# A change to a kernel

A Trainium2 kernel in Tile for eight cores. Each change is traced through the code before it is run; then its result is given, and at the end why.

## The inputs

From the reference program:

~~~python
kernel_name = 'mk_xattn_ffn_d1_seqx_r2_866993'
~~~

The reference program's inputs, by name, type and shape, before any split over the cores:

~~~text
x: bfloat16 [8, 512, 512]
ctx_1024: bfloat16 [8, 77, 512]
L0_xattn_Wq: bfloat16 [512, 512]
L0_xattn_bq: bfloat16 [512]
L0_xattn_Wk: bfloat16 [512, 512]
L0_xattn_bk: bfloat16 [512]
L0_xattn_Wv: bfloat16 [512, 512]
L0_xattn_bv: bfloat16 [512]
L0_ffn_W_qkv: bfloat16 [512, 1536]
L0_ffn_b_qkv: bfloat16 [1536]
L0_ffn_W_gate: bfloat16 [512, 8]
L0_ffn_b_gate: bfloat16 [8]
L0_ffn_W_experts: bfloat16 [8, 512, 512]
L0_ffn_b_experts: bfloat16 [8, 512]
~~~

## The kernel

This version passes the check below.

~~~python
import concourse.bass as bass
from concourse import mybir
from concourse.libnrt import (
    PhysicalAddress,
    get_dma_mask_from_physical,
    logical_to_physical_core_id,
)
from concourse.masks import make_identity
BF = mybir.dt.bfloat16
F32 = mybir.dt.float32
ACT = mybir.ActivationFunctionType
OP = mybir.AluOpType
AX = mybir.AxisListType
ENG = mybir.EngineType
GROUP = [list(range(8))]
CORES = ("core_a", "core_b", "hbm")
D, S, E, H, NE = 512, 512, 77, 16, 8
EPS = 1e-5
def input_shard_spec():
    return {"x": (CORES, None, None), "ctx_1024": (CORES, None, None), "L0_xattn_Wk": (CORES, None)}
BOUND = 60.0
def fallback(tc, nc, psum, wk, att, q2T, k2T, vaug, blk, ident, scale):
    qm = wk.tile([128, 128], BF, name="fqm", bufs=1)
    mx = wk.tile([128, 1], F32, name="fmx", bufs=1)
    pr = wk.tile([128, S], BF, name="fpr", bufs=1)
    pT = wk.tile([128, 4, 128], BF, name="fpT", bufs=1)
    ri = wk.tile([128, 1], F32, name="fri", bufs=1)
    with tc.For_i(0, 4, 1) as qt, tc.For_i(0, 4, 1) as g:
        for j in range(4):
            sc = psum.tile([128, S], F32, name="fsc", tag="sc")
            tp = psum.tile([128, 4, 128], BF, name="ftp", tag="po0")
            po = psum.tile([128, 33], F32, name="fpo", tag="po1")
            nc.vector.tensor_scalar(qm[:], q2T[:, bass.ds(g, 1), bass.ds(qt * 128, 128)].squeeze(1), blk[:, j : j + 1], None, OP.mult)
            nc.tensor.matmul(sc[:], qm[:], k2T[:, bass.ds(g, 1), :].squeeze(1), start=True, stop=True)
            nc.vector.tensor_reduce(mx[:], sc[:], axis=AX.X, op=OP.max)
            nc.vector.tensor_scalar(mx[:], mx[:], -scale, None, OP.mult)
            nc.scalar.activation(pr[:], sc[:], ACT.Exp, bias=mx[:], scale=scale)
            for kt in range(4):
                nc.tensor.transpose(tp[:, kt, :], pr[:, kt * 128 : (kt + 1) * 128], ident[:])
            nc.vector.tensor_copy(pT[:], tp[:])
            for kt in range(4):
                nc.tensor.matmul(
                    po[:], pT[:, kt, :], vaug[:, kt, bass.ds(g * 4 + j, 1), :].squeeze(1), start=(kt == 0), stop=(kt == 3)
                )
            nc.vector.reciprocal(ri[:], po[:, 32:33])
            nc.vector.tensor_scalar(
                att[:, bass.ds(qt, 1), bass.ds(g * 128 + j * 32, 32)].squeeze(1), po[:, 0:32], ri[:], None, OP.mult
            )
def kernel(tc, ins, outs):
    nc = tc.nc
    out = outs[0]
    x_d = ins["x"][0]
    ext_d = ins["ctx_1024"][0]
    def wt(ap):
        return ap.rearrange("(t p) f -> p t f", p=128)
    with (
        tc.sbuf_pool(name="const", bufs=1) as cst,
        tc.sbuf_pool(name="wts", bufs=1) as wp,
        tc.sbuf_pool(name="act", bufs=1) as ap_,
        tc.sbuf_pool(name="work", bufs=2) as wk,
        tc.sbuf_pool(name="es", bufs=3) as esp,
    ):
        x = ap_.tile([128, 4, D], BF, name="x")
        xr = wt(x_d)
        wq = wp.tile([128, 4, D], BF, name="wq")
        wks = wp.tile([64, D], BF, name="wks")
        ext = wp.tile([E, D], BF, name="ext")
        wv = wp.tile([128, 4, D], BF, name="wv")
        wqkv = wp.tile([128, 4, 3 * D], BF, name="wqkv")
        wg = wp.tile([128, 4, NE], BF, name="wg")
        we = wp.tile([128, NE, 4, D], BF, name="we")
        rows = wp.tile([12, 128], BF, name="rows")
        bvb = cst.tile([128, D], BF, name="bvb")
        bv2b = cst.tile([128, D], BF, name="bv2b")
        bgb = cst.tile([128, NE], BF, name="bgb")
        bex = cst.tile([NE, D], BF, name="bex")
        ident = cst.tile([128, 128], BF, name="ident")
        make_identity(nc, ident[:])
        nc.gpsimd.dma_start(out=rows[0:4, :], in_=ins["L0_xattn_bq"][:].rearrange("(a b) -> a b", b=128))
        wq_d = wt(ins["L0_xattn_Wq"][:, :])
        nc.sync.dma_start(out=wks[:], in_=ins["L0_xattn_Wk"][:, :])
        nc.scalar.dma_start(out=wq[:, 0, :], in_=wq_d[:, 0, :])
        for a in range(1, 4):
            nc.sync.dma_start(out=wq[:, a, :], in_=wq_d[:, a, :])
        for t in range(4):
            nc.sync.dma_start(out=x[:, t, :], in_=xr[:, t, :])
        nc.gpsimd.dma_start(out=rows[4:12, :], in_=ins["L0_ffn_b_qkv"][0 : 2 * D].rearrange("(a b) -> a b", b=128))
        nc.sync.dma_start(out=ext[:], in_=ext_d)
        nc.sync.dma_start(out=wv[:], in_=wt(ins["L0_xattn_Wv"][:, :]))
        zt = cst.tile([128, S], BF, name="zt")
        nc.vector.memset(zt[:], 0.0)
        negh = cst.tile([128, 4], F32, name="negh")
        nc.vector.memset(negh[:], -0.5)
        iota8 = cst.tile([128, NE], F32, name="iota8")
        nc.gpsimd.iota(iota8[:], pattern=[[1, NE]], base=0, channel_multiplier=0, allow_small_or_imprecise_dtypes=True)
        blk = cst.tile([128, 4], F32, name="blk")
        nc.gpsimd.memset(blk[:], 1.0)
        nc.gpsimd.affine_select(
            out=blk[:], in_=blk[:], pattern=[[-32, 4]], base=0, channel_multiplier=1, compare_op=OP.is_ge, fill=0.0
        )
        nc.gpsimd.affine_select(
            out=blk[:], in_=blk[:], pattern=[[32, 4]], base=31, channel_multiplier=-1, compare_op=OP.is_ge, fill=0.0
        )
        ones = cst.tile([128, 1], F32, name="ones")
        nc.gpsimd.memset(ones[:], 1.0)
        oneb = cst.tile([128, 1], BF, name="oneb")
        nc.gpsimd.memset(oneb[:], 1.0)
        mine = wp.tile([128, 5, 64], BF, name="mine")
        nc.gpsimd.memset(mine[:, 4, :], 0.0)
        every = wp.tile([128, 5, 8, 64], BF, name="every")
        vaug = ap_.tile([128, 4, H, 33], BF, name="vaug")
        nc.gpsimd.memset(vaug[:, :, :, 32:33], 1.0)
        dmy = cst.tile([128, 1], F32, name="dmy")
        xb = ap_.tile([128, 4, D], BF, name="xb", tag="xb")
        x1 = ap_.tile([128, 4, D], BF, name="x1")
        h = ap_.tile([128, 4, D], BF, name="h", tag="h")
        hT = ap_.tile([128, 4, S], BF, name="hT")
        h2 = ap_.tile([128, 4, D], BF, name="h2")
        h2T = ap_.tile([128, 4, S], BF, name="h2T")
        x1b = ap_.tile([128, 4, D], BF, name="x1b", tag="xb")
        att = ap_.tile([128, 4, D], BF, name="att", tag="vtok")
        q2T = ap_.tile([128, 4, S], BF, name="q2T", tag="qT")
        k2T = ap_.tile([128, 4, S], BF, name="k2T", tag="h")
        hs = ap_.tile([128, NE, 4, S], BF, name="hs", tag="hs")
        cb = ap_.tile([128, NE, S], BF, name="cb")
        cT = wk.tile([NE, 4, 128], BF, name="cT", bufs=1)
        flag = wk.tile([1, 1], mybir.dt.int32, name="flag", bufs=1)
        with tc.manual_schedule(engines={ENG.PE, ENG.Activation, ENG.DVE, ENG.Pool, ENG.SP}):
            with tc.psum_pool(name="psA", bufs=1) as psA:
                def tpt():
                    return psA.tile([128, 4, 128], BF, name="tp", tag="tp", bufs=2)
                def mmt():
                    return psA.tile([128, S], F32, name="mm", tag="mm", bufs=4)
                nc.scalar.activation(dmy[:], zt[:, 0:1], ACT.Exp)
                st = wk.tile([128, 4, 6], F32, name="st", bufs=1)
                mv = wk.tile([128, 4, 2], F32, name="mv", bufs=1)
                sd = wk.tile([128, 4], F32, name="sd", bufs=1)
                rs = wk.tile([128, 4], F32, name="rs", bufs=1)
                extT = wp.tile([128, 4, E], BF, name="extT")
                bT = cst.tile([128, 12], F32, name="bT")
                bqT = cst.tile([128, 4], BF, name="bqT")
                def bn(t):
                    nc.vector.bn_stats(st[:, t, :], x[:, t, :])
                def agg(t):
                    nc.vector.bn_aggr(mv[:, t, :], st[:, t, :])
                def rstd1(q):
                    nc.vector.tensor_scalar(sd[:, q], mv[:, q, 1], EPS, None, OP.add)
                    rstd(q)
                def rstd(q):
                    nc.gpsimd.tensor_tensor(rs[:, q], sd[:, q], negh[:, q], OP.pow)
                xs = wk.tile([128, 4], F32, name="xs", bufs=1)
                sq = wk.tile([128, 4], F32, name="sq", bufs=1)
                def sum3():
                    jk = wk.tile([128, D], BF, name="jk")
                    nc.scalar.activation(jk[:], x[:, 3, :], ACT.Copy, accum_out=xs[:, 3:4])
                def sq3():
                    jk = wk.tile([128, D], BF, name="jk")
                    nc.scalar.activation(
                        jk[:], x[:, 3, :], ACT.Square, bias=xs[:, 3:4], scale=-float(D), accum_out=sq[:, 3:4]
                    )
                def var3():
                    nc.vector.tensor_scalar(sd[:, 2:3], mv[:, 2, 1:2], EPS, None, OP.add)
                    nc.vector.tensor_scalar(mv[:, 3, 0:1], xs[:, 3:4], 1.0 / D, None, OP.mult)
                    nc.vector.tensor_scalar(sd[:, 3:4], sq[:, 3:4], 1.0 / D**3, EPS, OP.mult, OP.add)
                def norm(t):
                    nc.vector.tensor_scalar(
                        h[:, t, :], x[:, t, :], mv[:, t, 0:1], rs[:, t : t + 1], OP.subtract, OP.mult
                    )
                def warm(n, wu=None):
                    if wu is None:
                        wu = mmt()
                    for _ in range(n):
                        nc.tensor.matmul(wu[:], zt[:, :128], zt[:], start=True, stop=True)
                    return wu
                def transp(src, dstT, t, dve=False):
                    tp = tpt()
                    for c in range(4):
                        nc.tensor.transpose(tp[:, c, :], src[:, t, c * 128 : (c + 1) * 128], ident[:])
                    (nc.vector.tensor_copy if dve else nc.scalar.copy)(dstT[:, :, t * 128 : (t + 1) * 128], tp[:])
                warm(5)
                wqT = ap_.tile([128, 4, D], BF, name="wqT", tag="vtok")
                wkT = wp.tile([128, 4, 64], BF, name="wkT")
                vext = wk.tile([E, D], BF, name="vext", bufs=1)
                def wk_tr():
                    tp = tpt()
                    for hh in range(4):
                        nc.tensor.transpose(tp[:, hh, :64], wks[:, hh * 128 : (hh + 1) * 128], ident[:64, :64])
                    nc.scalar.copy(wkT[:], tp[:, :, :64])
                def wq_tr(a, dve=False):
                    tp = psA.tile([128, 4, 128], BF, name="tpm", tag="mm", bufs=4)
                    for hh in range(4):
                        nc.tensor.transpose(tp[:, hh, :], wq[:, a, hh * 128 : (hh + 1) * 128], ident[:])
                    (nc.vector.tensor_copy if dve else nc.scalar.copy)(wqT[:, :, a * 128 : (a + 1) * 128], tp[:])
                def v_tok(t, dve=False):
                    pv = mmt()
                    for a in range(4):
                        nc.tensor.matmul(
                            pv[:], hT[:, a, t * 128 : (t + 1) * 128], wv[:, a, :], start=(a == 0), stop=(a == 3)
                        )
                    (nc.vector.tensor_copy if dve else nc.scalar.copy)(vtok[:, t, :], pv[:])
                wk_tr()
                wq_tr(0)
                wq_tr(1, True)
                wq_tr(2)
                bn(0)
                agg(0)
                rstd1(slice(0, 1))
                wq_tr(3)
                tpb = psA.tile([128, 12], BF, name="tpb", tag="ss", bufs=2)
                nc.tensor.transpose(tpb[:, 0:4], rows[0:4, :], ident[:4, :4])
                nc.scalar.copy(bqT[:], tpb[:, 0:4])
                pb_ = psA.tile([1, 64], F32, name="pb_", tag="ss", bufs=2)
                for hh in range(4):
                    nc.tensor.matmul(pb_[:], bqT[:, hh : hh + 1], wkT[:, hh, :], start=(hh == 0), stop=(hh == 3))
                nc.scalar.copy(mine[0:1, 4, :], pb_[:])
                pm_ = psA.tile([128, 4, 64], F32, name="pm_", tag="ss", bufs=2)
                for a in range(4):
                    for hh in range(4):
                        nc.tensor.matmul(
                            pm_[:, a, :], wqT[:, hh, a * 128 : (a + 1) * 128], wkT[:, hh, :],
                            start=(hh == 0), stop=(hh == 3),
                        )
                nc.scalar.copy(mine[:, 0:4, :], pm_[:])
                vtok = ap_.tile([128, 4, D], BF, name="vtok", tag="vtok")
                with tc.collective(replica_groups=GROUP, shared_outs=[every[:]], sems=1) as cc0:
                    cc0.remote_dma_broadcast_einops(every[:], mine[:], remote_sem=cc0.sems[0], repeat="R p a j -> S p a R j")
                    bn(1)
                    agg(1)
                    rstd1(slice(1, 2))
                    norm(0)
                    warm(3)
                    sum3()
                    transp(h, hT, 0)
                    bn(2)
                    sq3()
                    agg(2)
                    norm(1)
                    tp = tpt()
                    for a in range(4):
                        nc.tensor.transpose(tp[:, a, :E], ext[:, a * 128 : (a + 1) * 128], ident[:E, :E])
                    nc.scalar.copy(extT[:], tp[:, :, :E])
                    v_tok(0)
                    transp(h, hT, 1, dve=True)
                    var3()
                    rstd(slice(2, 4))
                    norm(2)
                    norm(3)
                    tpb2 = psA.tile([128, 12], BF, name="tpb2", tag="ss", bufs=2)
                    nc.tensor.transpose(tpb2[:], rows[:], ident[:12, :12])
                    nc.scalar.copy(bT[:], tpb2[:])
                    pe_ = mmt()
                    for a in range(4):
                        nc.tensor.matmul(pe_[:E, :], extT[:, a, :], wv[:, a, :], start=(a == 0), stop=(a == 3))
                    nc.scalar.copy(vext[:], pe_[:E, :])
                    cc0.wait_inc(cc0.sems[0], 16, acquire=[every[:]])
                pbt = psA.tile([128, 4], F32, name="pbt", tag="ss", bufs=2)
                for c in range(4):
                    nc.tensor.matmul(
                        pbt[:, c : c + 1], every[0:1, 4, 2 * c : 2 * c + 2, :].rearrange("p r j -> p (r j)"), oneb[0:1, :], start=True, stop=True
                    )
                bpT = wk.tile([128, 4], F32, name="bpT", bufs=1)
                nc.vector.tensor_copy(bpT[:], pbt[:])
                fence = nc.dram_tensor("fence", [128, 4], F32)
                nc.sync.dma_start(out=fence[:, :], in_=bpT[:])
                nc.sync.dma_start(out=bvb[:], in_=ins["L0_xattn_bv"][:].partition_broadcast(128))
                wqkv_d = wt(ins["L0_ffn_W_qkv"][:, :])
                for j in (2, 1, 0):
                    nc.sync.dma_start(out=wqkv[:, :, j * D : (j + 1) * D], in_=wqkv_d[:, :, j * D : (j + 1) * D])
                nc.sync.dma_start(out=wg[:], in_=wt(ins["L0_ffn_W_gate"][:, :]))
                nc.sync.dma_start(out=bgb[:], in_=ins["L0_ffn_b_gate"][:].partition_broadcast(128))
                nc.sync.dma_start(out=bv2b[:], in_=ins["L0_ffn_b_qkv"][2 * D : 3 * D].partition_broadcast(128))
                nc.sync.dma_start(out=bex[:], in_=ins["L0_ffn_b_experts"][:, :])
                for e in range(NE):
                    nc.sync.dma_start(out=we[:, e], in_=wt(ins["L0_ffn_W_experts"][e]))
                pT = ap_.tile([128, 4, S], BF, name="pT", tag="qT")
                prod = ap_.tile([128, 4, S], BF, name="prod", tag="hs")
                def p_mm(c, i):
                    q = slice(256 * i, 256 * i + 256)
                    pp = mmt()
                    for a in range(4):
                        nc.tensor.matmul(
                            pp[:, :256], every[:, a, 2 * c : 2 * c + 2, :].rearrange("p r j -> p (r j)"), hT[:, a, q],
                            start=(a == 0), stop=(a == 3),
                        )
                    nc.scalar.activation(pT[:, c, q], pp[:, :256], ACT.Identity, bias=bpT[:, c : c + 1])
                    nc.vector.tensor_tensor(prod[:, c, q], pT[:, c, q], hT[:, c, q], OP.mult)
                nm = wk.tile([128, 4], F32, name="nm", bufs=1)
                ee = wk.tile([128, 4, E + 1], BF, name="ee", bufs=1)
                ssum = wk.tile([128, 4], F32, name="ssum", bufs=1)
                rr = wk.tile([128, 4], F32, name="rr", bufs=1)
                dg = wk.tile([128, 4, 128], BF, name="dg", bufs=1)
                eT = wk.tile([E, 4, 128], BF, name="eT", bufs=1)
                def s_mm(i):
                    ps = psA.tile([128, 2, E + 1], F32, name="ps_s", tag="ss", bufs=2)
                    for u in range(2):
                        q = slice((2 * i + u) * 128, (2 * i + u + 1) * 128)
                        for c in range(4):
                            nc.tensor.matmul(ps[:, u, :E], pT[:, c, q], extT[:, c, :], start=(c == 0), stop=(c == 3))
                    for u in range(2):
                        q = slice((2 * i + u) * 128, (2 * i + u + 1) * 128)
                        for c in range(4):
                            nc.tensor.matmul(
                                ps[:, u, E : E + 1], prod[:, c, q], oneb[:], start=(c == 0), stop=(c == 3)
                            )
                    nc.vector.tensor_reduce(nm[:, 2 * i : 2 * i + 2], ps[:], axis=AX.X, op=OP.max, negate=True)
                    return ps
                def exps(i, ps):
                    for u in range(2):
                        t = 2 * i + u
                        nc.scalar.activation(
                            ee[:, t, :], ps[:, u, :], ACT.Exp, bias=nm[:, t : t + 1], accum_out=ssum[:, t : t + 1]
                        )
                def e_tr(i, dve):
                    tp = tpt()
                    for t in (2 * i, 2 * i + 1):
                        nc.tensor.transpose(tp[:E, t % 2, :], ee[:, t, :E], ident[:])
                    (nc.vector.tensor_copy if dve else nc.scalar.copy)(eT[:, 2 * i : 2 * i + 2, :], tp[:E, 0:2, :])
                    for t in (2 * i, 2 * i + 1):
                        nc.vector.tensor_scalar(dg[:, t, :], ident[:], ee[:, t, E : E + 1], None, OP.mult)
                    nc.vector.reciprocal(rr[:, 2 * i : 2 * i + 2], ssum[:, 2 * i : 2 * i + 2])
                for t in range(4):
                    nc.gpsimd.tensor_tensor(xb[:, t, :], x[:, t, :], bvb[:], OP.add)
                p_mm(0, 0)
                transp(h, hT, 2)
                transp(h, hT, 3, dve=True)
                for c in range(1, 4):
                    p_mm(c, 0)
                p_mm(0, 1)
                p_mm(1, 1)
                ps0 = s_mm(0)
                p_mm(2, 1)
                exps(0, ps0)
                p_mm(3, 1)
                v_tok(1)
                e_tr(0, True)
                ps1 = s_mm(1)
                exps(1, ps1)
                lg = wk.tile([128, 4, NE], F32, name="lg", bufs=1)
                def x1_mm(t, px=None):
                    if px is None:
                        px = mmt()
                    nc.tensor.matmul(px[:], dg[:, t, :], vtok[:, t, :], start=True, stop=False)
                    nc.tensor.matmul(px[:], eT[:, t, :], vext[:], start=False, stop=True)
                    return px
                def x1_ev(t, px):
                    nc.vector.scalar_tensor_tensor(
                        x1[:, t, :], px[:], rr[:, t : t + 1], xb[:, t, :], OP.mult, OP.add,
                        accum_out=xs[:, t : t + 1],
                    )
                def x1_stat(t):
                    jk = wk.tile([128, D], BF, name="jk")
                    nc.scalar.activation(
                        jk[:], x1[:, t, :], ACT.Square, bias=xs[:, t : t + 1], scale=-float(D), accum_out=sq[:, t : t + 1]
                    )
                def x1_var(i):
                    q = slice(2 * i, 2 * i + 2)
                    nc.vector.tensor_scalar(sd[:, q], sq[:, q], 1.0 / D**3, EPS, OP.mult, OP.add)
                    rstd(q)
                    nc.vector.tensor_scalar(xs[:, q], xs[:, q], -1.0 / D, None, OP.mult)
                def x1_norm(t):
                    nc.vector.tensor_scalar(
                        h2[:, t, :], x1[:, t, :], xs[:, t : t + 1], rs[:, t : t + 1], OP.add, OP.mult
                    )
                def x1_bn(t):
                    nc.vector.bn_stats(st[:, t, :], x1[:, t, :])
                def x1_bn_norm(t):
                    nc.vector.tensor_scalar(
                        h2[:, t, :], x1[:, t, :], mv[:, t, 0:1], rs[:, t : t + 1], OP.subtract, OP.mult
                    )
                def gate_mm(i):
                    pg = psA.tile([128, 2, NE], F32, name="pg", tag="ss", bufs=2)
                    for t in (2 * i, 2 * i + 1):
                        for a in range(4):
                            nc.tensor.matmul(
                                pg[:, t % 2, :], h2T[:, a, t * 128 : (t + 1) * 128], wg[:, a, :],
                                start=(a == 0), stop=(a == 3),
                            )
                    return pg
                def gate_ev(i, pg):
                    nc.vector.tensor_tensor(
                        lg[:, 2 * i : 2 * i + 2, :], pg[:], bgb[:].unsqueeze(1).to_broadcast([128, 2, NE]), OP.add
                    )
                def v_ops(pool, t, eng):
                    cell = {}
                    def mm(a):
                        if a == 0:
                            cell["pv"] = pool.tile(
                                [128, D], F32, name="pv2", tag="mm" if pool is psA else "pm", bufs=4 if pool is psA else 2
                            )
                        nc.tensor.matmul(
                            cell["pv"][:], h2T[:, a, t * 128 : (t + 1) * 128], wqkv[:, a, 2 * D :],
                            start=(a == 0), stop=(a == 3),
                        )
                        if a == 3:
                            src = cell["pv"][:].rearrange("p (h d) -> p h d", d=32)
                            if eng is nc.scalar:
                                eng.copy(vaug[:, t, :, 0:32], src)
                            else:
                                eng.tensor_copy(vaug[:, t, :, 0:32], src)
                    return [(lambda a=a: mm(a)) for a in range(4)]
                mq = wk.tile([128, 2, 4], F32, name="mq", bufs=1)
                def qk_ops(pool, c, j, lo=0, hi=S):
                    cell = {}
                    def mm(a):
                        if a == 0:
                            cell["pq"] = pool.tile(
                                [128, S], F32, name="pq2", tag="mm" if pool is psA else "pm", bufs=4 if pool is psA else 2
                            )
                        pq = cell["pq"]
                        nc.tensor.matmul(
                            pq[:, lo:hi], wqkv[:, a, j * D + c * 128 : j * D + (c + 1) * 128], h2T[:, a, lo:hi],
                            start=(a == 0), stop=(a == 3),
                        )
                        if a == 3 and pool is not psA:
                            qk_ev(c, j, pq, lo, hi)
                    return cell, [(lambda a=a: mm(a)) for a in range(4)]
                def qk_ev_act(c, j, pq, lo, hi):
                    nc.scalar.activation(
                        (q2T, k2T)[j][:, c, lo:hi], pq[:, lo:hi], ACT.Identity, bias=bT[:, 4 + 4 * j + c : 5 + 4 * j + c]
                    )
                def qk_ev(c, j, pq, lo, hi):
                    nc.vector.tensor_scalar(
                        (q2T, k2T)[j][:, c, lo:hi], pq[:, lo:hi], bT[:, 4 + 4 * j + c : 5 + 4 * j + c], None, OP.add
                    )
                def qk_abs(c, j):
                    nc.vector.tensor_reduce(
                        mq[:, j, c : c + 1], (q2T, k2T)[j][:, c, :], axis=AX.X, op=OP.max, apply_absolute_value=True
                    )
                px = [x1_mm(0), x1_mm(1)]
                x1_ev(0, px[0])
                x1_stat(0)
                x1_ev(1, px[1])
                x1_stat(1)
                v_tok(2)
                e_tr(1, True)
                v_tok(3)
                px += [x1_mm(2), x1_mm(3)]
                x1_var(0)
                x1_norm(0)
                x1_norm(1)
                x1_ev(2, px[2])
                x1_ev(3, px[3])
                transp(h2, h2T, 0)
                x1_stat(2)
                x1_stat(3)
                transp(h2, h2T, 1, dve=True)
                for f in v_ops(psA, 0, nc.vector):
                    f()
                x1_var(1)
                for j in (1, 0):
                    cell, fs = qk_ops(psA, 0, j, 0, 256)
                    for f in fs:
                        f()
                    qk_ev_act(0, j, cell["pq"], 0, 256)
                x1_norm(2)
                x1_norm(3)
                vf = v_ops(psA, 1, nc.vector)
                for f in vf[:3]:
                    f()
                transp(h2, h2T, 2)
                transp(h2, h2T, 3, dve=True)
                vf[3]()
                cell, fs = qk_ops(psA, 0, 0, 256, 512)
                for f in fs:
                    f()
                qk_ev_act(0, 0, cell["pq"], 256, 512)
                pg0 = gate_mm(0)
                pg1 = gate_mm(1)
                gate_ev(0, pg0)
                gate_ev(1, pg1)
                for t in range(4):
                    nc.gpsimd.tensor_tensor(x1b[:, t, :], x1[:, t, :], bv2b[:], OP.add)
            m8 = wk.tile([128, 4, NE], F32, name="m8", bufs=1)
            i8 = wk.tile([128, 4, NE], mybir.dt.uint32, name="i8", bufs=1)
            i8f = wk.tile([128, 4, 2], F32, name="i8f", bufs=1)
            ge = wk.tile([128, 4, NE], F32, name="ge", bufs=1)
            gs = wk.tile([128, 4], F32, name="gs", bufs=1)
            k0 = wk.tile([128, 4, NE], F32, name="k0", bufs=1)
            k1 = wk.tile([128, 4, NE], F32, name="k1", bufs=1)
            comb = wk.tile([128, 4, NE], BF, name="comb", bufs=1)
            def gate_top():
                for t in range(4):
                    nc.vector.max(m8[:, t, :], lg[:, t, :])
                nc.vector.tensor_tensor(ge[:], lg[:], m8[:, :, 0:1].to_broadcast([128, 4, NE]), OP.subtract)
                for t in range(4):
                    nc.vector.max_index(i8[:, t, :], m8[:, t, :], lg[:, t, :])
                nc.vector.tensor_copy(i8f[:], i8[:, :, 0:2])
                iob = iota8[:].unsqueeze(1).to_broadcast([128, 4, NE])
                nc.vector.tensor_tensor(k0[:], iob, i8f[:, :, 0:1].to_broadcast([128, 4, NE]), OP.is_equal)
                nc.vector.tensor_tensor(k1[:], iob, i8f[:, :, 1:2].to_broadcast([128, 4, NE]), OP.is_equal)
                nc.vector.tensor_tensor(k0[:], k0[:], k1[:], OP.add)
            def gate_exp():
                nc.scalar.activation(ge[:], ge[:], ACT.Exp)
            def gate_comb():
                nc.vector.tensor_reduce(gs[:], ge[:], axis=AX.X, op=OP.add)
                nc.vector.reciprocal(gs[:], gs[:])
                nc.vector.tensor_tensor(k0[:], k0[:], ge[:], OP.mult)
                nc.vector.tensor_tensor(comb[:], k0[:], gs[:].unsqueeze(2).to_broadcast([128, 4, NE]), OP.mult)
            def gate_rest(pool):
                tp = pool.tile([128, 4, 128], BF, name="ctp", tag="pm", bufs=2)
                for t in range(4):
                    nc.tensor.transpose(tp[:NE, t, :], comb[:, t, :], ident[:])
                nc.vector.tensor_copy(cT[:], tp[:NE])
                cdram = nc.dram_tensor("cdram", [NE, S], BF)
                nc.sync.dma_start(out=cdram[:, :], in_=cT[:].rearrange("e t s -> e (t s)"))
                nc.sync.dma_start(
                    out=cb[:],
                    in_=cdram[:, :].rearrange("e s -> (e s)").partition_broadcast(128).rearrange("p (e s) -> p e s", e=NE),
                )
            def hs_ev(e):
                nc.vector.tensor_tensor(hs[:, e], h2T[:], cb[:, e, :].unsqueeze(1).to_broadcast([128, 4, S]), OP.mult)
            recv = [ap_.tile([128, 8, D], BF, name=f"recv{t}") for t in range(4)]
            stage = [ap_.tile([128, D], BF, name=f"stage{t}") for t in range(4)]
            scale = 1.0 / (32.0**0.5)
            with tc.psum_pool(name="psB", bufs=1, reuse_waits="tile") as psB:
                state = {"pm": {}}
                def moe_pm(t):
                    if t not in state["pm"]:
                        state["pm"][t] = psB.tile([128, D], F32, name="pm", tag="pm", bufs=2)
                    return state["pm"][t]
                def moe_ops(t, lo=0, hi=D):
                    def bias():
                        nc.tensor.matmul(moe_pm(t)[:, lo:hi], cT[:, t, :], bex[:, lo:hi], start=True, stop=False)
                    def mm(e, a):
                        nc.tensor.matmul(
                            moe_pm(t)[:, lo:hi], hs[:, e, a, t * 128 : (t + 1) * 128], we[:, e, a, lo:hi],
                            start=False, stop=(e == NE - 1 and a == 3),
                        )
                    return [bias] + [(lambda e=e, a=a: mm(e, a)) for e in range(NE) for a in range(4)]
                fill = qk_ops(psB, 0, 1, 256, 512)[1] + v_ops(psB, 2, nc.vector) + v_ops(psB, 3, nc.vector)
                for c in range(1, 4):
                    for j in (1, 0):
                        fill += qk_ops(psB, c, j)[1]
                def moe_ev(t):
                    nc.vector.tensor_tensor(stage[t][:], moe_pm(t)[:], x1b[:, t, :], OP.add)
                mark = []
                for t in range(2):
                    fill += moe_ops(t) + [lambda t=t: moe_ev(t)]
                    mark.append(len(fill))
                fill += moe_ops(2)
                done = [0]
                def filler(n):
                    for f in fill[done[0] : done[0] + n]:
                        f()
                    done[0] = min(len(fill), done[0] + n)
                def guard(pb_ap):
                    mp = wk.tile([128, 4], F32, name="mp", bufs=1)
                    mp4 = wk.tile([128, 4, 4], F32, name="mp4", bufs=1)
                    nc.vector.tensor_tensor(mp[:], mq[:, 0, :], mq[:, 1, :], OP.mult)
                    nc.vector.tensor_tensor(
                        mp4[:], mp[:].unsqueeze(2).to_broadcast([128, 4, 4]),
                        blk[:].unsqueeze(1).to_broadcast([128, 4, 4]), OP.mult,
                    )
                    pb = pb_ap
                    nc.tensor.matmul(
                        pb, ones[:], mp4[:].rearrange("p a b -> p (a b)"), start=False, stop=True, skip_group_check=True
                    )
                    fl = wk.tile([1, 1], F32, name="fl", bufs=1)
                    nc.vector.tensor_reduce(fl[:], pb, axis=AX.X, op=OP.max)
                    nc.vector.tensor_scalar(flag[:], fl[:], BOUND / scale, None, OP.is_le)
                po = None
                units = [(g, kt) for g in range(4) for kt in range(4)]
                pend = None
                HS = {4: (0,), 5: (1,), 6: (2,), 7: (3, 4), 8: (5,), 9: (6, 7)}
                ABS = {10: 0, 11: 1, 12: 2, 13: 3}
                FILL = [7, 6, 6, 6, 6, 6] + [6] * 10
                def av(g, kt, es, po, j0, j1):
                    for j in range(j0, j1):
                        for qt in range(4):
                            nc.tensor.matmul(
                                po[qt // 2][:, qt % 2, j, :], es[:, j, qt * 128 : (qt + 1) * 128],
                                vaug[:, kt, 4 * g + j, :],
                                start=(kt == 0 and j == 0 and qt % 2 == 0), stop=(kt == 3), skip_group_check=True,
                            )
                def po_ev(g, po):
                    for i in range(2):
                        ri = wk.tile([128, 2, 4], F32, name="ri")
                        nc.vector.reciprocal(ri[:], po[i][:, :, :, 32])
                        nc.vector.tensor_tensor(
                            att[:, 2 * i : 2 * i + 2, g * 128 : (g + 1) * 128].rearrange("p u (j d) -> p u j d", d=32),
                            po[i][:, :, :, 0:32], ri[:].unsqueeze(3).to_broadcast([128, 2, 4, 32]), OP.mult,
                        )
                for r, (g, kt) in enumerate(units):
                    sc = psB.tile([128, 4, S], F32, name="sc", tag="sc")
                    es = esp.tile([128, 4, S], BF, name="es")
                    for j in range(4):
                        nc.tensor.matmul(
                            sc[:, j, :], k2T[32 * j : 32 * j + 32, g, kt * 128 : (kt + 1) * 128],
                            q2T[32 * j : 32 * j + 32, g, :], start=True, stop=True,
                        )
                    for u in range(2):
                        nc.scalar.activation(
                            es[:, 2 * u : 2 * u + 2, :], sc[:, 2 * u : 2 * u + 2, :], ACT.Exp, scale=scale
                        )
                    if r == 0:
                        gate_top()
                        gate_exp()
                    if pend:
                        av(*pend, 2, 4)
                        if pend[1] == 3:
                            po_ev(pend[0], pend[3])
                    if kt == 0:
                        pot = [psB.tile([128, 280], F32, name=f"po{i}", tag=f"po{i}") for i in range(2)]
                        po = [p[:, :264].rearrange("p (u j d) -> p u j d", u=2, j=4) for p in pot]
                    if r == 1:
                        gate_rest(psB)
                    filler(FILL[r])
                    for e in HS.get(r, ()):
                        hs_ev(e)
                    if r == 0:
                        gate_comb()
                    if r in ABS:
                        qk_abs(ABS[r], 0)
                        qk_abs(ABS[r], 1)
                    if r == 14:
                        guard(pot[1][0:1, 264:280])
                    av(g, kt, es, po, 0, 2)
                    pend = (g, kt, es, po)
                av(*pend, 2, 4)
                po_ev(pend[0], pend[3])
                with tc.collective(replica_groups=GROUP, shared_outs=[r[:] for r in recv], sems=6) as cc:
                    def send(i, t, lo, hi):
                        if t < 2:
                            nc.vector.tensor_tensor(stage[t][:], stage[t][:], att[:, t, :], OP.add)
                        else:
                            nc.vector.tensor_tensor(stage[t][:, lo:hi], moe_pm(t)[:, lo:hi], x1b[:, t, lo:hi], OP.add)
                        rows_t = out[:, t * 128 : (t + 1) * 128, lo:hi].rearrange("r p d -> p r d")
                        for arm in tc.SwitchCoreId([ENG.Pool, ENG.SP], n=256):
                            me = arm.logical % 8
                            dst = logical_to_physical_core_id(arm.logical - me, arm.node_id_4, trn_type="TRN2")
                            if me:
                                pa = PhysicalAddress.from_phys(dst, node_id=arm.node_id_4)
                                cc.remote_dma(
                                    recv[t][:, me, lo:hi], stage[t][:, lo:hi], remote_sem=cc.sems[i], pid=pa.pnc,
                                    routing_id=pa.rid, dma_engine_mask=get_dma_mask_from_physical(arm.pa.phys, dst),
                                )
                            else:
                                cc.wait_entry_barrier(synchronizes=[recv[t][:, :, lo:hi]])
                                n = sum(
                                    get_dma_mask_from_physical(
                                        logical_to_physical_core_id(arm.logical + r, arm.node_id_4, trn_type="TRN2"), dst
                                    ).bit_count()
                                    for r in range(1, 8)
                                )
                                nc.sync.dma_start(out=rows_t[:, 0, :], in_=stage[t][:, lo:hi])
                                cc.wait_inc(cc.sems[i], n, acquire=[recv[t][:, :, lo:hi]])
                                nc.sync.dma_start(out=rows_t[:, 1:, :], in_=recv[t][:, 1:, lo:hi])
                    safe = nc.values_load(
                        flag[:], min_val=0, max_val=1,
                        skip_runtime_bounds_check_because="the flag is the result of a comparison",
                    )
                    with tc.If(safe < 1):
                        fallback(tc, nc, psB, wk, att, q2T, k2T, vaug, blk, ident, scale)
                    for t in (2, 3):
                        nc.gpsimd.tensor_tensor(x1b[:, t, :], att[:, t, :], x1b[:, t, :], OP.add)
                    for t in range(4):
                        if t < 2:
                            filler(max(0, mark[t] - done[0]))
                            send(t, t, 0, D)
                        elif t == 2:
                            filler(len(fill))
                            send(2, 2, 0, D)
                        else:
                            for k, (lo, hi) in enumerate(((0, 256), (256, 384), (384, 512))):
                                state["pm"].pop(3, None)
                                for f in moe_ops(3, lo, hi):
                                    f()
                                send(3 + k, 3, lo, hi)
~~~

## The check

Each version is built for the chip and then run in the instruction-level simulator with its race detector on. The run must end, and the outputs must be finite and agree with the reference within bounds. A version can fail by a data race, a semaphore race, a deadlock, NaN or inf, wrong values, a read of memory that it has not written, or a refusal by the build. The simulator fills memory that was never written with NaN and refuses most reads of bytes that still belong to an earlier tile. Tile gives a tile its slot at its first write; tiles of one tag take their slots in the order in which the code first writes them, while other ready work may be reordered; a deadlock over slots is found when the kernel is built. The race detector takes semaphore waits and drains, with what follows from them, as order. Queue order serves between TensorE's matmuls and transposes, except in the row-tile case below; on another engine it does not order a compute instruction's write after an earlier compute instruction's read, whatever the distance. It also counts as data races, when nothing orders them, two engines on one PSUM bank and 32-partition quadrant, reads included; two matmuls from different row tiles of one tiling mode into one bank and quadrant; and two Pool instructions in which different Q7 cores both read or both write the same 16 partitions, the cores being counted from each operand's start partition. A wait on an engine's compute instruction covers its earlier compute instructions. Most reads of SBUF or PSUM bytes last written under another tensor's name are refused, padding included.

## Change 1, to the kernel above

~~~diff
--- before.py
+++ after.py
@@ -201,14 +201,14 @@
                 wk_tr()
                 wq_tr(0)
                 wq_tr(1, True)
+                tpb = psA.tile([128, 12], BF, name="tpb", tag="ss", bufs=2)
+                nc.tensor.transpose(tpb[:, 0:4], rows[0:4, :], ident[:4, :4])
+                nc.vector.tensor_copy(bqT[:], tpb[:, 0:4])
                 wq_tr(2)
                 bn(0)
                 agg(0)
                 rstd1(slice(0, 1))
                 wq_tr(3)
-                tpb = psA.tile([128, 12], BF, name="tpb", tag="ss", bufs=2)
-                nc.tensor.transpose(tpb[:, 0:4], rows[0:4, :], ident[:4, :4])
-                nc.scalar.copy(bqT[:], tpb[:, 0:4])
                 pb_ = psA.tile([1, 64], F32, name="pb_", tag="ss", bufs=2)
                 for hh in range(4):
                     nc.tensor.matmul(pb_[:], bqT[:, hh : hh + 1], wkT[:, hh, :], start=(hh == 0), stop=(hh == 3))
@@ -240,9 +240,9 @@
                         nc.tensor.transpose(tp[:, a, :E], ext[:, a * 128 : (a + 1) * 128], ident[:E, :E])
                     nc.scalar.copy(extT[:], tp[:, :, :E])
                     v_tok(0)
-                    transp(h, hT, 1, dve=True)
                     var3()
                     rstd(slice(2, 4))
+                    transp(h, hT, 1, dve=True)
                     norm(2)
                     norm(3)
                     tpb2 = psA.tile([128, 12], BF, name="tpb2", tag="ss", bufs=2)
@@ -310,13 +310,13 @@
                         nc.scalar.activation(
                             ee[:, t, :], ps[:, u, :], ACT.Exp, bias=nm[:, t : t + 1], accum_out=ssum[:, t : t + 1]
                         )
-                def e_tr(i, dve):
+                def e_tr(i, eng):
                     tp = tpt()
                     for t in (2 * i, 2 * i + 1):
                         nc.tensor.transpose(tp[:E, t % 2, :], ee[:, t, :E], ident[:])
-                    (nc.vector.tensor_copy if dve else nc.scalar.copy)(eT[:, 2 * i : 2 * i + 2, :], tp[:E, 0:2, :])
+                    nc.vector.tensor_copy(eT[:, 2 * i : 2 * i + 2, :], tp[:E, 0:2, :])
                     for t in (2 * i, 2 * i + 1):
-                        nc.vector.tensor_scalar(dg[:, t, :], ident[:], ee[:, t, E : E + 1], None, OP.mult)
+                        eng.tensor_scalar(dg[:, t, :], ident[:], ee[:, t, E : E + 1], None, OP.mult)
                     nc.vector.reciprocal(rr[:, 2 * i : 2 * i + 2], ssum[:, 2 * i : 2 * i + 2])
                 for t in range(4):
                     nc.gpsimd.tensor_tensor(xb[:, t, :], x[:, t, :], bvb[:], OP.add)
@@ -332,7 +332,7 @@
                 exps(0, ps0)
                 p_mm(3, 1)
                 v_tok(1)
-                e_tr(0, True)
+                e_tr(0, nc.vector)
                 ps1 = s_mm(1)
                 exps(1, ps1)
                 lg = wk.tile([128, 4, NE], F32, name="lg", bufs=1)
@@ -431,8 +431,8 @@
                 x1_stat(0)
                 x1_ev(1, px[1])
                 x1_stat(1)
-                v_tok(2)
-                e_tr(1, True)
+                v_tok(2, dve=True)
+                e_tr(1, nc.gpsimd)
                 v_tok(3)
                 px += [x1_mm(2), x1_mm(3)]
                 x1_var(0)
@@ -444,9 +444,9 @@
                 x1_stat(2)
                 x1_stat(3)
                 transp(h2, h2T, 1, dve=True)
+                x1_var(1)
                 for f in v_ops(psA, 0, nc.vector):
                     f()
-                x1_var(1)
                 for j in (1, 0):
                     cell, fs = qk_ops(psA, 0, j, 0, 256)
                     for f in fs:
@@ -455,10 +455,11 @@
                 x1_norm(2)
                 x1_norm(3)
                 vf = v_ops(psA, 1, nc.vector)
-                for f in vf[:3]:
+                for f in vf[:2]:
                     f()
                 transp(h2, h2T, 2)
                 transp(h2, h2T, 3, dve=True)
+                vf[2]()
                 vf[3]()
                 cell, fs = qk_ops(psA, 0, 0, 256, 512)
                 for f in fs:
@@ -561,9 +562,9 @@
                 po = None
                 units = [(g, kt) for g in range(4) for kt in range(4)]
                 pend = None
-                HS = {4: (0,), 5: (1,), 6: (2,), 7: (3, 4), 8: (5,), 9: (6, 7)}
+                HS = {4: (0,), 5: (1,), 6: (2, 3), 7: (4,), 8: (5, 6), 9: (7,)}
                 ABS = {10: 0, 11: 1, 12: 2, 13: 3}
-                FILL = [7, 6, 6, 6, 6, 6] + [6] * 10
+                FILL = [9, 6, 6, 6, 6, 6] + [6] * 10
                 def av(g, kt, es, po, j0, j1):
                     for j in range(j0, j1):
                         for qt in range(4):
@@ -603,8 +604,11 @@
                         pot = [psB.tile([128, 280], F32, name=f"po{i}", tag=f"po{i}") for i in range(2)]
                         po = [p[:, :264].rearrange("p (u j d) -> p u j d", u=2, j=4) for p in pot]
                     if r == 1:
+                        filler(4)
                         gate_rest(psB)
-                    filler(FILL[r])
+                        filler(FILL[r] - 4)
+                    else:
+                        filler(FILL[r])
                     for e in HS.get(r, ()):
                         hs_ev(e)
                     if r == 0:
~~~

### Trace

1. Hunks in order.
   - (a) `tpb`, its transpose of `rows[0:4, :]` and the write of `bqT` move between `wq_tr(1, True)` and `wq_tr(2)`; the copy goes from ScalarE to VectorE. Tag "ss", 2 slots.
   - (b) `transp(h, hT, 1, dve=True)` moves behind `var3()` and `rstd(slice(2, 4))`. Tag "tp".
   - (c) `e_tr` takes an engine; `dg` is written by `eng`, `eT` always by VectorE.
   - (d) The calls become `e_tr(0, nc.vector)`, `v_tok(2, dve=True)`, `e_tr(1, nc.gpsimd)`. Tag "mm", `vtok`, `dg`.
   - (e) `x1_var(1)` moves before the `v_ops(psA, 0, ...)` loop.
   - (f) `vf[2]` moves behind two transposes.
   - (g) `HS` and `FILL[0]` change; round 1 is split 4 + 2 around `gate_rest`. Tag "pm", `hs`, `cT`.

2. Hunk (a): is `bqT` written before its read, and does "ss" still turn over? The writer is `nc.vector.tensor_copy(bqT[:], tpb[:, 0:4])`; the reader is the later `pb_` matmul on TensorE, a dependency Tile tracks. The source columns 0:4 are exactly those transposed, from rows 0:4, which the first gpsimd DMA fills. "ss" is first written as tpb, pb_, pm_, in the old order; `pm_` takes tpb's slot once the copy has read it. VectorE may read bf16 from PSUM, and the count of 4 two-byte elements is even, so the transpose lands as addressed. On VectorE the copy sits before `bn(0)` and waits only for TensorE work whose predecessors are earlier. Closed.

3. Hunk (b): can VectorE now wait on something that waits on the moved copy? `var3` needs `sq[:, 3:4]` and `xs[:, 3:4]` from ScalarE and `mv[:, 2, 1:2]` from `agg(2)`. ScalarE's order is `sum3`, the hT copy for t=0, `sq3`, the extT copy, the `v_tok(0)` copy. The first copy needs `norm(0)`, earlier on VectorE; `v_tok(0)` needs hT slice 0 and `wv`. None needs hT slice 1. The "tp" tiles are transp 0, ext, transp 1; the third takes the first's slot after ScalarE's copy, with no VectorE work behind `var3` involved. `norm(2)` still follows `rstd`. No cycle.

4. Hunk (c): is the Pool form of `dg` legal? `eng.tensor_scalar(dg[:, t, :], ident[:], ee[:, t, E : E + 1], None, OP.mult)` has `dg`, `ident` and `ee` all in SBUF, so the ban on GpSimd touching PSUM is respected; the PSUM read `tp[:E, 0:2, :]` stays on `nc.vector`. The pointer scalar is bf16. The Trainium skill, on the VectorE page, grants VectorE a [P, 1] scalar at its own dtype; for GpSimd the Trainium skill does not say. The printed lines show no refusal, so this stays a residual risk of a build refusal.

5. Hunk (c), ordering. The Pool instructions for t=2 and t=3 write different columns, all from partition 0 with 128 partitions, so each Q7 core keeps its own 16 partitions. `ee` column 77 is written by the `exps(1, ps1)` activations over all 78 columns, before the read. The reader is `x1_mm(2)` and `x1_mm(3)`, traced after `e_tr(1, ...)`, so Tile places a Pool-to-TensorE wait. Pool then runs `rstd` of `x1_var(0)`; its inputs come from x1 tiles 0 and 1, which do not depend on `dg` 2 and 3. Pool's own wait is on `exps(1)`, which needs `s_mm(1)` and its `nm` reduce, both earlier.

6. Hunk (d): does "mm" lock up with VectorE freeing `v_tok(2)`? With four slots the sequence is v_tok(1), px0, px1, v_tok(2), v_tok(3), px2, px3. v_tok(3) reuses v_tok(1), freed by ScalarE before `exps(1)`. px2 and px3 reuse px0 and px1, freed by `x1_ev(0)` and `x1_ev(1)`, which precede the v_tok(2) copy on VectorE. The `e_tr(1)` eT copy follows it and waits for transposes that TensorE issues after v_tok(2)'s matmuls and before v_tok(3). ScalarE's `x1_stat(0)` and `x1_stat(1)` wait only for those `x1_ev` calls. `vtok[:, 2, :]` is written before `x1_mm(2)`. The suspicion does not hold.

7. Hunk (e): `x1_var(1)` needs `sq` 2 and 3 from `x1_stat(2)` and `x1_stat(3)`. Those need `x1_ev(2)` and `x1_ev(3)`, and on ScalarE they stand behind the h2T copy of tile 0, whose source `x1_norm(0)` is earlier on VectorE. VectorE then evacuates `v_ops` 0; the `h2T` columns and any "mm" slot that TensorE waits for meanwhile come from earlier VectorE or ScalarE work. No loop.

8. Hunk (f): the group of `vf` stays open across `transp(h2, h2T, 2)` and 3. Those write "tp" tiles, other banks than the "mm" tile, so their clearing of has_written bits does not reach the open group. `vf` reads h2T columns 128:256, complete since the `dve=True` copy of tile 1. Order a=0..3 is kept.

9. Hunk (g): does a moe matmul now read an `hs` expert before `hs_ev` writes it? Fill indices: 0–3 k part, 4–7 v2, 8–11 v3, 12–35 the q/k groups, 36 bias, 37+4e+a the mm's, 69 `moe_ev(0)`. Cumulative after each round: 9, 15, 21, 27, 33, 39, 45, 51, 57, 63, 69.
   - r=4 runs 27–32, then writes hs 0. r=5 runs 33–38, reaching e=0 a=1; then hs 1.
   - r=6 runs 39–44, through all of e=1; then hs 2, 3. r=7 runs 45–50, e=2 and e=3 a=0,1; then hs 4.
   - r=8 runs 51–56, rest of e=3 and all of e=4; then hs 5, 6. r=9 runs 57–62, e=5 and e=6 a=0,1; then hs 7.
   - r=10 runs 63–68, rest of e=6 and e=7.
   Each expert is written at least one round earlier. All eight still occur once.

10. Tag "pm" in rounds 0 and 1, two slots. r=0 writes pq (A), v2 (B), and index 8 opens v3 (A, once pq's evacuation is done). r=1's `filler(4)` runs 9–12: v3 ends and is evacuated, and index 12 opens c=1 j=1 (B, after v2's copy). Then ctp takes A after v3's copy, while B stays open. `filler(2)` runs 13 and 14 into B; r=2 runs 15, evacuates B, and index 16 takes a slot freed by the evacuated ctp or B. At no point are three live. The cT copy needs comb from `gate_comb`, emitted at the end of r=0, and comb needs no later "pm" tile.

11. Scores and the rest. k2T chunk 0 upper half ends at index 3, needed from r=2; vaug kt=2, 3 end at 7 and 11, before `av` of r=2 and r=3. g=1 ends at 19 before r=4, g=2 at 27 before r=8, g=3 at 35 before r=12. The loop ends with done = 99; marks are 70 and 104, so `send` for t=0 adds 0 and t=1 adds 5, reaching `moe_ev(1)`. The bias at 36 (r=5) reads `cT`, written in r=1.

12. Weighing: the order, slot and accumulation checks close. The riskiest new access is the Pool write of `dg` from a bf16 pointer scalar; its order is closed by the dependency into `nc.tensor.matmul(px[:], dg[:, t, :], ...)`, and its placement by all three operands lying in SBUF. A build refusal of that scalar dtype on Pool is the only residue. The forecast is a pass.

Verdict before the run: it passes the check (chance of passing: 85 in 100).

### Result

The version passed the check.

## Why change 1 passed

A near version read memory that it had not written, or went out of bounds:

~~~text
concourse.bass_interp.WorkerFailure: Worker process crashed during simulation: 1 (exit code 1), 2 (exit code 1), 3 (exit code 1), 4 (exit code 1), 5 (exit code 1), 6 (exit code 1), 7 (exit code 1), 8 (exit code 1)
Worker 1 raised RuntimeError: Attempt to read data for sbuf tensor hs_170 (id: 40) accessed memory that's uninitialized
(The other workers' errors are in this exception's `raised`, and on stderr.)
~~~

From that version to this one:

~~~diff
--- before.py
+++ after.py
@@ -563,5 +563,5 @@
                 units = [(g, kt) for g in range(4) for kt in range(4)]
                 pend = None
-                HS = {4: (0,), 5: (1,), 6: (2,), 7: (3, 4), 8: (5,), 9: (6, 7)}
+                HS = {4: (0,), 5: (1,), 6: (2, 3), 7: (4,), 8: (5, 6), 9: (7,)}
                 ABS = {10: 0, 11: 1, 12: 2, 13: 3}
                 FILL = [9, 6, 6, 6, 6, 6] + [6] * 10
~~~

The place most easily broken is the lead of `hs_ev(e)` over the MoE matmuls in `fill`. Inside a round `filler(FILL[r])` is traced before `for e in HS.get(r, ())`, so an expert must be written in an earlier round than its first read. In `fill` the bias is index 36 and expert `e`, chunk `a` is 37 + 4e + a.

`FILL[0]` going from 7 to 9 pulls every later index two places ahead. Round 7 now runs 45 to 50, reaching expert 3 at 49; round 9 runs 57 to 62, reaching expert 6 at 61. The line that keeps this right is `HS = {4: (0,), 5: (1,), 6: (2, 3), 7: (4,), 8: (5, 6), 9: (7,)}`: expert 3 is written in round 6 and expert 6 in round 8.

The near version keeps 9 but has `7: (3, 4)` and `9: (6, 7)`, so expert 3 is read in round 7 before its write. Its message, a read of uninitialized `hs_170`, fits; the expert is not named, so expert 3 is the likely one. In the earlier passing kernel `FILL[0]` of 7 protected the same `HS`: round 7 ended at 48, the end of expert 2. The rule is in the code's trace order, and the message confirms it.

The trace in hindsight. The forecast was right. Step 9 decided it: its cumulative counts 9, 15, ... 69 and its expert positions recount correctly, and each expert's write precedes its first read by a round. Step 10's "pm" slots and step 11's fill ends also recount. Step 4 left open whether the builder takes a bf16 pointer scalar on Pool; the passing run settles that for the build and the simulator, and a chip was not run.

To carry over. When a filler quota changes in a software-interleaved loop, recount cumulative indices per round and check that each buffer slice is written in a round before the one whose filler first reads it.
